# A change to a kernel

A Trainium2 kernel in raw Bass. Each change is traced through the code before it is run; then its result is given, and at the end why.

## The inputs

From the reference program:

~~~python
kernel_name = 'mk_prb_d2_jaxref_r8_09b2d6'
~~~

The reference program's inputs, by name, type and shape:

~~~text
L0_attn_x: float32 [8, 512, 128]
L0_attn_norm_w: float32 [128]
L0_attn_Wq: float32 [128, 128]
L0_attn_Wk: float32 [128, 128]
L0_attn_Wv: float32 [128, 128]
L0_attn_Wqf: float32 [8, 16]
L0_attn_Wkf: float32 [8, 16]
L0_attn_Wout: float32 [256, 128]
L0_ffn_w1_w: float32 [512, 128]
L0_ffn_w1_s: float32 [512]
L0_ffn_w2_w: float32 [512, 128]
L0_ffn_w2_s: float32 [512]
L0_ffn_h1_w: float32 [512, 512]
L0_ffn_h1_s: float32 [512]
L0_ffn_h2_w: float32 [512, 512]
L0_ffn_h2_s: float32 [512]
L0_ffn_w3_w: float32 [128, 512]
L0_ffn_w3_s: float32 [128]
L1_attn_Wq: float32 [128, 128]
L1_attn_bq: float32 [128]
L1_attn_Wk: float32 [128, 128]
L1_attn_bk: float32 [128]
L1_attn_Wv: float32 [128, 128]
L1_attn_bv: float32 [128]
L1_attn_Wo: float32 [128, 128]
L1_attn_bo: float32 [128]
L1_attn_ln_gamma: float32 [128]
L1_attn_ln_beta: float32 [128]
L1_ffn_Wg: float32 [8, 128]
L1_ffn_W1: float32 [8, 128, 512]
L1_ffn_b1: float32 [8, 512]
L1_ffn_W2: float32 [8, 512, 128]
L1_ffn_b2: float32 [8, 128]
~~~

## The kernel

This version passes the check below. Parts that the changes do not touch are left out, as marked.

~~~python
from contextlib import ExitStack
import math
import concourse.bass as bass
from concourse import mybir
F32 = mybir.dt.float32
F32R = mybir.dt.float32r
BF16 = mybir.dt.bfloat16
I32 = mybir.dt.int32
U32 = mybir.dt.uint32
ALU = mybir.AluOpType
ACT = mybir.ActivationFunctionType
AX_X = mybir.AxisListType.X
P = 128
NB, T = 8, 512
FIRST, LAST = 0, NB - 1
NT = T // P
H, D = 16, 8
G, HG = 4, 4
ROWS = 32
FC = 4
E = 8
WIN = 64
WQ = P + WIN
LIN, CAUSAL, SLIDE = range(3)
# ... lines 25 to 32 left out
SLIDE_N = {j: min(WQ, T - P * j) for j in range(NT)}
SLOTS = 4
LOW = 2 * NT * WQ
SENT, PLACED = 3 * 16, HG * 16
SETUP_LOADS, FIRST_LOADS, LATER_LOADS, EXPERT_LOADS = 5, 10, 21, 2
ROUTING = 6
K2 = 2
ROW = P + 2
STRIDE = NB * T + P
TILES = NB * T // P + E - 1
AFTER = E * STRIDE
REGION = AFTER + P * E
NOWHERE = 1 << 16
XB, OB, WB = 8, 4, 4
def tri_units(tag):
    return [f"{tag}{u}" for p in range(H // 2) for u in (f"{2 * p}a", f"{2 * p}b", f"{2 * p + 1}a", f"{2 * p + 1}b", f"_{p}")]
def slide_units(tag):
    return [f"{tag}{h}{u}" for h in range(H) for u in "ab"]
GROUP = 10
PAIRS = G * GROUP
LIN_UNITS, CMAX_UNITS, CAUSAL_UNITS = tri_units("lin"), tri_units("cmax"), tri_units("causal")
SMAX_UNITS, SLIDE_UNITS = slide_units("smax"), slide_units("slide")
HALF = PAIRS // 2
AHEAD, LEAD = 12, 8
def maxima(before):
    sliding = [("smax", n) for n in range(len(SMAX_UNITS))]
    return sliding[:AHEAD] + [("cmax", n) for n in range(PAIRS)] + sliding[AHEAD:] if before else sliding
def scores_by(before, d):
    if not before:
        return 8 + (PAIRS - 8) * d // (len(SMAX_UNITS) - 1)
    return LEAD * d // AHEAD if d < AHEAD else LEAD + 61 * (d + 1 - AHEAD) // 60
def third_at(before):
    return 8 if before else 0
def turned_by(d):
    return {AHEAD + HALF + 2: 0, AHEAD + PAIRS + 2: 1}.get(d)
# ... lines 68 to 73 stand in the diff
        n = a % PAIRS
        if a < PAIRS:
# ... lines 76 to 82 stand in the diff
            a += 1
        units += ["third_layer"] if d == third_at(before) else []
        units += [(SMAX_UNITS if kind == "smax" else CMAX_UNITS)[n]]
        units += ["prefix"] if d == 5 and before else []
        units += ["gatesT"] if (kind, n) == ("cmax", 7) else []
        units += [f"causal_max{turned_by(d)}"] if before and turned_by(d) is not None else []
    while a < 2 * PAIRS:
        units += score(a)
        a += 1
    return units
def slide_order(before, this, after):
    units = []
    for n in range(len(SLIDE_UNITS)):
        units += [SLIDE_UNITS[n]] if this else []
        units += [f"rows{CAUSAL}_2"] if n == 2 and before else []
        units += ["hT1", "xnT1"] if n == 4 and after else []
        units += ["q1", "k1"] if n == 8 and after else []
        units += [f"rows{CAUSAL}_3"] if n == 10 and before else []
        units += ["qm1"] if n == 10 and after else []
        units += [f"cols{CAUSAL}"] if n == 13 and before else []
        units += [f"{which}{c}" for c in range(FC) for which in ("gate", "up")] if n == 14 and after else []
        units += ["mixed_causal"] if n == 18 and before else []
        units += [f"rows{SLIDE}_{SLIDE_TURN[n]}"] if n in SLIDE_TURN and this else []
    return units
def dense_order(this, after):
    units = ["h1_0"] if after else []
    units += [f"rows{SLIDE}_2"] if this else []
    units += ["h1_1", "v1", "h1_2"] if after else []
    units += [f"rows{SLIDE}_3"] if this else []
    units += ["h1_3"] if after else []
    units += [f"cols{SLIDE}"] if this else []
    units += ["h2_0"] if after else []
    units += ["mixed_first"] if this else []
    units += ["h2_1"] if after else []
    units += ["h2_2"] if after else []
# ... lines 118 to 122 left out
def tail_order():
    units, a = ["prefix"], 0
    def score(n):
        return [CAUSAL_UNITS[n]] + ([f"rows{CAUSAL}_{CAUSAL_TURN[n]}"] if n in CAUSAL_TURN else [])
    for n in range(PAIRS):
# ... lines 128 to 131 left out
    for a in range(a, PAIRS):
# ... lines 133 to 137 left out
BANKS = 7
# ... lines 139 to 143 left out
def places_of(units):
    at, done, place = 0, [0] * BANKS, {}
    passed = "h1_1" if "h1_1" in units else f"cols{SLIDE}"
    for unit in units:
        at += -len(units) % BANKS if unit == passed else 0
        place[unit] = at % BANKS, done[at % BANKS]
        done[at % BANKS] += 1
        at += 1
    return place
# ... lines 153 to 172 left out
def build(nc, dram, out):
    with ExitStack() as ctx:
# ... lines 175 to 207 left out
        lg, lgs, ex, exs, gates, rank = (sb(n, [P, NT, E]) for n in ("lg", "lgs", "ex", "exs", "gates", "rank"))
        above, equal = (hrow[:, n:n + 2, :].rearrange("p a (b e) -> p (a b) e", e=E * E) for n in (0, 2))
        m1, gsum, rsum = (sb(n, [P, NT]) for n in ("m1", "gsum", "rsum"))
        gatesT = sb("gatesT_s", [P, T])
        picks, place = sb("picks", [P, NT + 1, K2 * E], BF16), sb("place", [P, NT, K2 * E])
        base, base0 = sb("base", [P, K2 * E]), sb("base0", [P, K2 * E])
        slot, slot_i = sb("slot", [P, NT * K2]), sb("slot_i", [P, NT * K2], U32)
# ... lines 215 to 243 left out
        counts = {
# ... lines 245 to 248 left out
            "divided0": 2 * G, "divided1": G, "divided2": G, "choice_laps": 13,
# ... lines 250 to 254 left out
            "x1_ready": 1, "shifted": 1, "exped": 1, "gated": 1, "picked": 1, "placed": 1, "rows_filled": 2, "gates_filled": 1,
# ... lines 256 to 265 left out
        S = {name: ctx.enter_context(nc.semaphore(name)) for name in counts}
        def due(name, sequence, count):
            (b, ahead), each = sequence, counts[name]
            return b * each + (ahead * each + count)
# ... lines 270 to 277 left out
        def full_sem(run, unit):
            return S[f"full{PLACE[run[0]][unit][0]}"]
        def taken_sem(run, unit):
            return S[f"taken{PLACE[run[0]][unit][0]}"]
        def full_at(run, unit):
            return in_bank(run, unit) + 1
        def taken_at(run, unit):
            return in_bank(run, unit) + 1
        def bank_of(run, unit):
            return bank[PLACE[run[0]][unit][0]]
# ... lines 288 to 302 left out
        def _(sp):
# ... lines 304 to 334 left out
            def split_and_send(run, sequence, name):
# ... lines 336 to 338 left out
                sp.wait_ge(taken_sem(run, name), taken_at(run, name))
# ... lines 340 to 343 left out
            def place_max(run, unit, mrow, to, sem):
                sp.wait_ge(taken_sem(run, unit), taken_at(run, unit))
# ... lines 346 to 353 left out
            def store(run, result_of):
                sp.wait_ge(taken_sem(run, "mixed_causal"), taken_at(run, "mixed_causal"))
# ... lines 356 to 361 left out
            def body(run, before, this, after):
# ... lines 363 to 365 left out
                if this:
                    place_max(run, "slide_max", mrow_s, Q1, "placed_s")
# ... lines 368 to 374 left out
                if after:
                    if this:
                        sp.wait_ge(taken_sem(run, SLIDE_UNITS[-1]), taken_at(run, SLIDE_UNITS[-1]))
# ... lines 378 to 420 left out
        def _(pe):
            def to_bank(run, unit):
                free = in_bank(run, unit)
                if not isinstance(free, int) or free > 0:
                    pe.wait_ge(taken_sem(run, unit), free)
                return bank_of(run, unit)
            def wait_taken(run, unit):
                pe.wait_ge(taken_sem(run, unit), taken_at(run, unit))
            def turn(run, unit, tile, rows=P):
# ... lines 430 to 432 left out
                mm.then_inc(full_sem(run, unit), 1)
            def project(run, unit, w, x):
                pe.matmul(to_bank(run, unit)[:, :], w, x, start=True, stop=True).then_inc(full_sem(run, unit), 1)
            def project_rows(run, unit, x, w, n=P):
# ... lines 437 to 439 left out
                mm.then_inc(full_sem(run, unit), 1)
            def dense(run, unit, w, src, c, parts=range(FC)):
                to = bank_of(run, unit) if parts[0] else to_bank(run, unit)
                for k in parts:
                    mm = pe.matmul(to[:, :], w[:, k, c * P:(c + 1) * P], src[k], start=(k == 0), stop=(k == FC - 1))
                if parts[-1] == FC - 1:
                    mm.then_inc(full_sem(run, unit), 1)
            def scores_into(run, unit, parts):
# ... lines 448 to 450 left out
                mm.then_inc(full_sem(run, unit), 1)
            def q_part(buf, h, a, n):
                return buf[:, h // HG, a:a + n]
            def slide_max(run, n):
# ... lines 455 to 509 left out
            def turn_max(run, unit, mx, last):
                wait_taken(run, last)
                pe.transpose(to_bank(run, unit)[0:mx.shape[1], 0:P], mx, ident[:, :]).then_inc(full_sem(run, unit), 1)
# ... lines 513 to 518 left out
            def mix_causal(run):
# ... lines 520 to 525 left out
                mm.then_inc(full_sem(run, "mixed_causal"), 1)
            def mix_first(run):
# ... lines 528 to 533 left out
                mm.then_inc(full_sem(run, "mixed_first"), 1)
            def third_layer(run):
# ... lines 536 to 539 left out
                        mm = pe.matmul(to[:, t * P:(t + 1) * P], hidden_c[k][:, t * P:(t + 1) * P], w3T[:, k, :], start=(k == 0), stop=(k == FC - 1))
                mm.then_inc(full_sem(run, "third_layer"), 1)
            def prefix(run, now):
                pe.wait_ge(S["picked"], due("picked", now, 1))
                to = to_bank(run, "prefix")
                width = (NT + 1) * K2 * E
                pe.matmul(to[:, 0:width], before_p[:, :], picks[:, :, :].rearrange("p t n -> p (t n)"), start=True, stop=False, skip_group_check=True)
                for t in range(NT):
                    at = (t + 1) * K2 * E
                    mm = pe.matmul(to[:, at:width].rearrange("p (t n) -> p t n", n=K2 * E), ones[:, :],
                                   picks[:, t, :].unsqueeze(1).to_broadcast([P, NT - t, K2 * E]), start=False, stop=t == NT - 1, skip_group_check=True)
                mm.then_inc(full_sem(run, "prefix"), 1)
            def turn_gates(run, sequence):
                pe.wait_ge(S["gated"], due("gated", sequence, 1))
                turn(run, "gatesT", lambda t: gates[:, t, :], rows=E)
            def pairs_stage(run, before):
                _, b = run
                now, previous = (b, 0), (b, -1)
                def linear(n):
                    tri_scores(run, LIN_UNITS, K1, QM, n)
                    if n in LIN_WEIGH:
                        weigh(now, LIN, LIN_WEIGH[n], (SLIDE, previous) if before else None)
                    if n in LIN_TURN:
                        turn_heads(run, now, LIN, LIN_TURN[n])
                def beside_causal(n):
                    if before:
                        causal(run, previous, n)
                    if n == 5:
                        turn_heads(run, now, LIN, 2)
                    if n == 7:
                        weigh(now, LIN, 3)
                    if n == 15:
                        turn_heads(run, now, LIN, 3)
                    if n == 21:
                        turn_attn(run, LIN)
                    if before and n in CAUSAL_WEIGH:
# ... lines 576 to 582 stand in the diff
                a = 0
                for d, (kind, n) in enumerate(maxima(before)):
                    while a < scores_by(before, d):
                        linear(a) if a < PAIRS else beside_causal(a - PAIRS)
                        a += 1
                    if d == third_at(before):
                        if not before:
                            pe.wait_ge(S["w3_scaled"], 1)
                        third_layer(run)
                    if (kind, n) == ("smax", 0):
                        pe.wait_ge(S["slots_q1"], due("slots_q1", now, 16))
                    if (kind, n) == ("cmax", 0):
                        pe.wait_ge(S["slots_k2"], due("slots_k2", previous, PLACED))
                        pe.wait_ge(S["slots_q2"], due("slots_q2", previous, 16))
                    slide_max(run, n) if kind == "smax" else causal_max(run, n)
                    if d == 5 and before:
                        prefix(run, previous)
                    if (kind, n) == ("cmax", 7):
                        turn_gates(run, previous)
                    if before and turned_by(d) is not None:
                        turn_causal_max(run, turned_by(d))
                while a < 2 * PAIRS:
                    beside_causal(a - PAIRS)
                    a += 1
            def slide_stage(run, before, this, after):
                _, b = run
                now, nxt, previous = (b, 0), (b, 1), (b, -1)
                if this:
                    pe.wait_ge(S["placed_s"], due("placed_s", now, PLACED))
                for n in range(len(SLIDE_UNITS)):
                    if this:
                        slide_scores(run, n)
                    if n == 2 and before:
                        turn_heads(run, previous, CAUSAL, 2)
                    if n == 4 and after:
# ... lines 618 to 695 left out
            def tail_stage(run):
                previous = (LAST, 0)
                prefix(run, previous)
# ... lines 699 to 707 left out
                for n in range(PAIRS):
# ... lines 709 to 716 left out
                for a in range(a, PAIRS):
# ... lines 718 to 781 left out
        def _(act):
            def evacuate(run, unit, to, func, scale=1.0, bias=0.0):
                act.wait_ge(full_sem(run, unit), full_at(run, unit))
                return act.activation(to, bank_of(run, unit)[:, :], func, scale=scale, bias=bias)
            def split_hi(run, sequence, name, bias=0.0):
                evacuate(run, name, parts_of[name][0], ACT.Identity, bias=bias).then_inc(S[f"hi_{name}"], 1)
            def probs_from(run, unit, to, func, scale, bias, n=512):
                act.wait_ge(full_sem(run, unit), full_at(run, unit))
                bank = bank_of(run, unit)[:, 0:n]
                if len(to.shape) == 3:
                    bank = bank.rearrange("p (a n) -> p a n", a=2)
                return act.activation(to, bank, func, scale=scale, bias=bias).then_inc(taken_sem(run, unit), 1)
# ... lines 794 to 799 left out
            def tri_unit(run, units, slot, n, func, scale, bias):
                half, u = n % 5 // 2, n % 5
                if u == 4:
                    to = slot.rearrange("p (h n) -> p h n", h=2)[:, :, 1024:PROBS]
                else:
                    to = slot[:, PROBS * half + 512 * (u % 2):PROBS * half + 512 * (u % 2 + 1)]
# ... lines 806 to 809 left out
            def gelu(run, unit, to, scale):
                evacuate(run, unit, to, ACT.Gelu, scale=scale).then_inc(taken_sem(run, unit), 1)
            def linear_stage(run, before):
                now = (run[1], 0)
                for n in range(PAIRS):
# ... lines 815 to 817 left out
                    slot = pair_slot(now, LIN, p) if n % 5 == 0 else slot_of(LIN, p)
                    tri_unit(run, LIN_UNITS, slot, n, ACT.Square, 0.5, 1.0)
# ... lines 820 to 824 left out
            def causal_stage(run, before):
                _, b = run
                now, previous = (b, 0), (b, -1)
                for n in range(PAIRS):
                    if before:
                        slot = pair_slot(previous, CAUSAL, n // 5, (LIN, now)) if n % 5 == 0 else slot_of(CAUSAL, n // 5)
                        tri_unit(run, CAUSAL_UNITS, slot, n, ACT.Exp, SCALE, 0.0)
# ... lines 832 to 835 left out
            def tail_stage(run):
                previous = (LAST, 0)
                for n in range(PAIRS):
                    slot = pair_slot(previous, CAUSAL, n // 5, (SLIDE, previous)) if n % 5 == 0 else slot_of(CAUSAL, n // 5)
                    tri_unit(run, CAUSAL_UNITS, slot, n, ACT.Exp, SCALE, 0.0)
            def slide_stage(run, before, this, after):
# ... lines 842 to 844 left out
                for n in range(len(SLIDE_UNITS)):
                    if this:
                        p, at = n // 4, NT * WQ * (n % 4 // 2) + 2 * WQ * (n % 2)
                        slot = pair_slot(now, SLIDE, p, other) if n % 4 == 0 else slot_of(SLIDE, p)
                        width = WQ + P if n % 2 else 2 * WQ
                        probs_from(run, SLIDE_UNITS[n], slot[:, at:at + width], ACT.Exp, SCALE, 0.0, width)
                    if n == 4 and after:
                        evacuate(run, "hT1", hT[:, :], ACT.Identity, scale=norm_w[:, 0:1]).then_inc(taken_sem(run, "hT1"), 1)
# ... lines 853 to 857 left out
                    if n == 14 and after:
                        for c in range(FC):
                            evacuate(run, f"gate{c}", hidden_a[c], ACT.Silu, scale=s1[:, c:c + 1]).then_inc(taken_sem(run, f"gate{c}"), 1)
            def dense_stage(run, this, after):
# ... lines 862 to 872 left out
                if this:
                    evacuate(run, "hT2", hT[:, :], ACT.Identity, scale=gamma[:, 0:1], bias=beta[:, 0:1]).then_inc(taken_sem(run, "hT2"), 1)
# ... lines 875 to 886 left out
                    act.wait_ge(taken_sem(run, "q2"), taken_at(run, "q2"))
                    act.dma_start(view[2], low.bitcast(F32)).then_inc(S["sent_q2"], 16)
                if after:
# ... lines 890 to 892 left out
                    act.wait_ge(taken_sem(run, "h2_3"), taken_at(run, "h2_3"))
                    act.sem_inc(S["hidden_ready"], 1)
# ... lines 895 to 941 left out
        def _(pool):
            def mask_tri(run, sequence, kind, units, p):
                pair = slot_of(kind, p).rearrange("p (h n) -> p h n", h=2)
                last_unit = units[5 * p + 4]
                pool.wait_ge(taken_sem(run, last_unit), taken_at(run, last_unit))
                for n in range(2):
                    three = pair[:, n, :].rearrange("p (n c) -> p n c", c=256)[:, 0:5:2, 0:P]
                    pool.affine_select(out=three, in_=three, compare_op=ALU.is_ge, fill=0.0, base=0,
                                       pattern=[[0, 3], [1, P]], channel_multiplier=-1)
                last = pair[:, :, TRI_AT[3]:TRI_AT[3] + P]
                pool.affine_select(out=last, in_=last, compare_op=ALU.is_ge, fill=0.0, base=0,
                                   pattern=[[0, 2], [1, P]], channel_multiplier=-1).then_inc(S[f"masked{kind}"], 1)
            def mask_slide(run, p):
                last_unit = SLIDE_UNITS[4 * p + 3]
                pool.wait_ge(taken_sem(run, last_unit), taken_at(run, last_unit))
                tiles = slot_of(SLIDE, p)[:, 0:2 * NT * WQ].rearrange("p (n c) -> p n c", c=WQ)
                near, far = tiles[:, :, 0:WIN], tiles[:, :, P:WQ]
                pool.affine_select(out=near, in_=near, compare_op=ALU.is_ge, fill=0.0, base=0,
                                   pattern=[[0, 2 * NT], [1, WIN]], channel_multiplier=-1)
                pool.affine_select(out=far, in_=far, compare_op=ALU.is_ge, fill=0.0, base=-WIN,
# ... lines 962 to 966 left out
            def add_input(sequence):
                pool.wait_ge(S["xn1"], due("xn1", sequence, 1))
                pool.tensor_tensor(xa[:, :, :], x_in[:, :, :], xn[:, :, :], ALU.add).then_inc(S["xa_ready"], 1)
            def fill_rows(now):
# ... lines 971 to 973 left out
                pool.tensor_copy(rows[:, :, :, 0:P], xn[:, :, :].unsqueeze(2).to_broadcast([P, NT, K2, P])).then_inc(S["rows_filled"], 1)
                pool.tensor_copy(rows[:, :, :, P + 1].bitcast(I32), token[:, :].unsqueeze(2).to_broadcast([P, NT, K2])).then_inc(S["rows_filled"], 1)
                pool.wait_ge(S["rows_filled"], due("rows_filled", now, 2))
                pool.tensor_scalar(token[:, :], token[:, :], float(T), None, ALU.add).then_inc(S["token_laps"], 1)
                pool.wait_ge(S["token_laps"], due("token_laps", now, 1))
            def send_row(now, n):
                if n == 0:
                    pool.wait_ge(S["gates_filled"], due("gates_filled", now, 1))
                    pool.wait_ge(S["placed"], due("placed", now, 1))
                pool.indirect_dma_start(out=sorted_rows, out_offset=bass.IndirectOffsetOnAxis(ap=slot_i[:, n:n + 1], axis=0),
# ... lines 984 to 987 left out
            def add_tile(i):
# ... lines 989 to 994 left out
                pool.indirect_dma_start(out=out.rearrange("b t d -> (b t) d"),
                                        out_offset=bass.IndirectOffsetOnAxis(ap=tile_rows[:, i % XB, P + 1:P + 2].bitcast(U32), axis=0),
                                        in_=tile_out[:, i % OB, :], in_offset=None, bounds_check=NB * T - 1, oob_is_err=False,
                                        compute_op=ALU.add).then_inc(S[f"tile_added{i % OB}"], 16)
            def body(run, before, this, after):
# ... lines 1000 to 1018 left out
                pool.tensor_tensor(y[:, :, :], x1[:, :, :], bo1[:, :].unsqueeze(1).to_broadcast([P, NT, P]), ALU.add)\
                    .then_inc(S["y_init"], 1)
                pool.wait_ge(S["shifted"], due("shifted", now, 1))
                pool.tensor_tensor(ex[:, :, :], euler[:, :, :], lgs[:, :, :], ALU.pow).then_inc(S["exped"], 1)
                fill_rows(now)
            def set_routing():
                pool.iota(counted[:, 0:NT], [[P, NT]], base=0, channel_multiplier=1).then_inc(S["routing_set"], 1)
# ... lines 1026 to 1029 left out
                for k in range(K2):
                    last = pool.iota(counted[:, E * k:E * (k + 1)], [[STRIDE, E]], base=REGION * k, channel_multiplier=0)
# ... lines 1032 to 1034 left out
                pool.tensor_copy(base[:, :], counted[:, 0:K2 * E]).then_inc(S["routing_set"], 1)
                pool.wait_ge(S["routing_set"], 4)
                pool.iota(counted[:, :], [[1, K2 * TILES]], base=0, channel_multiplier=0)
                pool.memset(picks[:, NT, :], 0.0)
# ... lines 1039 to 1042 left out
                pool.affine_select(out=before_p[:, :], in_=ones[:, :], compare_op=ALU.is_gt, fill=0.0, base=0,
# ... lines 1044 to 1062 left out
            pool.tensor_tensor(w3T[:, :, :], w3T[:, :, :], s3.unsqueeze(1).to_broadcast([P, FC, P]), ALU.mult).then_inc(S["w3_scaled"], 1)
# ... lines 1064 to 1078 left out
        def _(dve):
            def lap(name, sequence, n, ins):
                ins.then_inc(S[name], 1)
                dve.wait_ge(S[name], due(name, sequence, n))
            def stats(sequence, nth, src, eps_inner):
                for t in range(NT):
                    last = dve.bn_stats(bn[:, t, :], src[:, t, :])
                lap(f"norm{nth}_laps", sequence, 1, last)
                for t in range(NT):
                    last = dve.bn_aggr(mv[:, t, :], bn[:, t, :])
                lap(f"norm{nth}_laps", sequence, 2, last)
                dve.tensor_scalar(pw[:, 0, :], mv[:, :, 1], EPS_LN, None, ALU.add)
                dve.tensor_scalar(pw[:, 1, :], mv[:, :, 1], 1.0 + eps_inner, eps_inner * EPS_LN, ALU.mult, ALU.add)\
                    .then_inc(S[f"stats{nth}"], 1)
            def normalize(sequence, nth, src):
                for n, to, name in ((1, hrow, "hrow"), (0, xn, "xn")):
                    dve.wait_ge(S[f"powered{nth}"], due(f"powered{nth}", sequence, 2 - n))
                    for t in range(NT):
                        last = dve.tensor_scalar(to[:, t, :], src[:, t, :], mv[:, t, 0:1], rs[:, n, t:t + 1], ALU.subtract, ALU.mult)
# ... lines 1098 to 1101 left out
            def take(run, unit, to, view=lambda x: x[:, :]):
                dve.wait_ge(full_sem(run, unit), full_at(run, unit))
                dve.tensor_copy(to, view(bank_of(run, unit))).then_inc(taken_sem(run, unit), 1)
            def split_lo(run, sequence, name, bias=None):
                high, low = parts_of[name]
                dve.wait_ge(S[f"hi_{name}"], due(f"hi_{name}", sequence, 1))
                if bias is None:
                    ins = dve.tensor_tensor(low, bank_of(run, name)[:, :], high.bitcast(F32), ALU.subtract)
                else:
                    ins = dve.scalar_tensor_tensor(out=low, in0=bank_of(run, name)[:, :], scalar=bias, in1=high.bitcast(F32),
                                                   op0=ALU.add, op1=ALU.subtract)
                ins.then_inc(taken_sem(run, name), 1)
            def v_heads(bank):
                return bank[:, :].rearrange("p (n d) -> p n d", d=D)
            def row_max(run, unit, parts):
                dve.wait_ge(full_sem(run, unit), full_at(run, unit))
                beside = masked[PLACE[run[0]][unit][0]]
                for to, at, mask in parts:
                    n = mask.shape[1]
                    last = dve.tensor_tensor_reduce(beside[:, at:at + n], bank_of(run, unit)[:, at:at + n], mask, 1.0, NEG, ALU.add, ALU.max, to)
                last.then_inc(taken_sem(run, unit), 1)
            def slide_max(run, n):
# ... lines 1124 to 1142 left out
            def negate_max(run, unit, mrow):
                dve.wait_ge(full_sem(run, unit), full_at(run, unit))
                dve.tensor_scalar(mrow[:, :], bank_of(run, unit)[0:mrow.shape[0], 0:P], -1.0, None, ALU.mult).then_inc(taken_sem(run, unit), 1)
            def copy_heads(sequence, kind, g):
                dve.wait_ge(S[f"heads_out{kind}"], due(f"heads_out{kind}", sequence, g + 1))
                dve.tensor_copy(ot[:, g % 2, :], heads[:, :]).then_inc(S[f"heads_copied{kind}"], 1)
            def divide_rows(run, sequence, kind, g):
                unit = f"rows{kind}_{g}"
                dve.wait_ge(full_sem(run, unit), full_at(run, unit))
                rows_in = bank_of(run, unit)[:, :].rearrange("p (t i r) -> p t i r", t=NT, r=ROWS)
                if kind == LIN:
                    lap("divided0", sequence, 2 * g + 1, dve.tensor_scalar(den[:, :, :], rows_in[:, :, :, D], EPS_LIN, None, ALU.add))
                    lap("divided0", sequence, 2 * g + 2, dve.reciprocal(rden[:, :, :], den[:, :, :]))
                else:
                    lap(f"divided{kind}", sequence, g + 1, dve.reciprocal(rden[:, :, :], rows_in[:, :, :, D]))
                to = attn[:, :, HG * D * g:HG * D * (g + 1)].rearrange("p t (i d) -> p t i d", d=D)
                dve.tensor_tensor(to, rows_in[:, :, :, 0:D], rden[:, :, :].unsqueeze(3).to_broadcast([P, NT, HG, D]), ALU.mult)\
                    .then_inc(taken_sem(run, unit), 1)
            def mask_middle(run, p):
                last_unit = SLIDE_UNITS[4 * p + 3]
                dve.wait_ge(taken_sem(run, last_unit), taken_at(run, last_unit))
                middle = slot_of(SLIDE, p)[:, 0:2 * NT * WQ].rearrange("p (n c) -> p n c", c=WQ)[:, :, WIN:P]
                dve.tensor_tensor(middle, middle, slide_top[:, :].unsqueeze(1).to_broadcast([P, 2 * NT, WIN]), ALU.min).then_inc(S["slide_middle"], 1)
            def by_expert(x):
                return x.rearrange("p t (k e) -> p t k e", e=E)
            def shift_logits(run, now):
                dve.wait_ge(taken_sem(run, "logits"), taken_at(run, "logits"))
                lap("choice_laps", now, 1, dve.tensor_reduce(m1[:, :], lg[:, :, :], AX_X, ALU.max))
                dve.tensor_tensor(lgs[:, :, :], lg[:, :, :], m1[:, :].unsqueeze(2).to_broadcast([P, NT, E]), ALU.subtract).then_inc(S["shifted"], 1)
            def choose_experts(now):
                other, own = lg[:, :, :].unsqueeze(2).to_broadcast([P, NT, E, E]), lg[:, :, :].unsqueeze(3).to_broadcast([P, NT, E, E])
                above4, equal4 = (x[:, :, :].rearrange("p t (e j) -> p t e j", j=E) for x in (above, equal))
                dve.tensor_tensor(above4, other, own, ALU.is_gt)
                lap("choice_laps", now, 2, dve.tensor_tensor(equal4, other, own, ALU.is_equal))
                lap("choice_laps", now, 3, dve.tensor_tensor(equal[:, :, :], equal[:, :, :], earlier[:, :].unsqueeze(1).to_broadcast([P, NT, E * E]), ALU.mult))
                lap("choice_laps", now, 4, dve.tensor_tensor(above[:, :, :], above[:, :, :], equal[:, :, :], ALU.add))
                lap("choice_laps", now, 5, dve.tensor_reduce(rank[:, :, :], above4, AX_X, ALU.add))
                for k in range(K2):
# ... lines 1181 to 1208 stand in the diff
            def list_tiles():
                def lap_list(n, ins):
                    ins.then_inc(S["list_laps"], 1)
                    dve.wait_ge(S["list_laps"], n)
                KE, KT, J = K2 * E, K2 * TILES, TILES - E + 2
                at = 0
                views = []
                for size in (KE, J, KT, KE * J, KE, K2 * E * E, KE, KE, KE, KT * E, KT, KT):
                    views.append(work[:, at:at + size])
                    at += size
                assert at <= WB * T
                n_rows, steps, tile_no, more, tiles, befores, starts, ends, jumps, done, expert, row = views
                def by_k(x):
                    return x.rearrange("p (k e) -> p k e", k=K2)
                dve.tensor_copy(tile_no, counted[:, :])
                lap_list(1, dve.tensor_tensor(n_rows, base[:, :], base0[:, :], ALU.subtract))
                lap_list(2, dve.tensor_scalar(steps, tile_no[:, 0:J], float(P), None, ALU.mult))
                lap_list(3, dve.tensor_tensor(more.rearrange("p (n j) -> p n j", j=J), n_rows.unsqueeze(2).to_broadcast([P, KE, J]),
                                              steps.unsqueeze(1).to_broadcast([P, KE, J]), ALU.is_gt))
                lap_list(4, dve.tensor_reduce(tiles, more.rearrange("p (n j) -> p n j", j=J), AX_X, ALU.add))
                four = befores.rearrange("p (k e j) -> p k e j", k=K2, j=E)
                lap_list(5, dve.tensor_tensor(four, by_k(tiles).unsqueeze(2).to_broadcast([P, K2, E, E]),
                                              earlier[:, :].rearrange("p (e j) -> p e j", j=E).unsqueeze(1).to_broadcast([P, K2, E, E]), ALU.mult))
                lap_list(6, dve.tensor_reduce(by_k(starts), four, AX_X, ALU.add))
                dve.tensor_tensor(ends, starts, tiles, ALU.add)
                lap_list(7, dve.tensor_scalar(jumps, tiles, -float(P), float(STRIDE), ALU.mult, ALU.add))
                past = done.rearrange("p (k i e) -> p k i e", k=K2, e=E)
                lap_list(8, dve.tensor_tensor(past, tile_no[:, 0:TILES].unsqueeze(1).unsqueeze(3).to_broadcast([P, K2, TILES, E]),
                                              by_k(ends).unsqueeze(2).to_broadcast([P, K2, TILES, E]), ALU.is_ge))
                lap_list(9, dve.tensor_reduce(by_k(expert), past, AX_X, ALU.add))
                lap_list(10, dve.tensor_scalar(expert, expert, float(E - 1), None, ALU.min))
                dve.tensor_copy(list_e[:, :], expert)
                lap_list(11, dve.tensor_tensor(past, past, by_k(jumps).unsqueeze(2).to_broadcast([P, K2, TILES, E]), ALU.mult))
                lap_list(12, dve.tensor_reduce(by_k(row), past, AX_X, ALU.add))
                lap_list(13, dve.scalar_tensor_tensor(out=row, in0=tile_no, scalar=float(P), in1=row, op0=ALU.mult, op1=ALU.add))
                lap_list(14, dve.tensor_scalar(row[:, TILES:KT], row[:, TILES:KT], float(REGION - P * TILES), None, ALU.add))
                lap_list(15, dve.tensor_copy(list_r[:, :], row))
                dve.sem_inc(S["lists_ready"], 1)
            def stage_tile(i):
                if i == 0:
                    dve.wait_ge(S["expert_weights"], 16 * EXPERT_LOADS)
                if i >= WB:
                    dve.wait_ge(S["tile_out_full"], i - WB + 1)
                e = dve.value_load(list_e[0:1, i:i + 1], min_val=0, max_val=E - 1)
                dve.tensor_copy(w_in[:, i % WB, :].unsqueeze(1), W1[:, bass.ds(e, 1), :])
                dve.tensor_copy(tile_b1[:, i % WB, :].unsqueeze(1), b1[:, :].rearrange("p (e c) -> p e c", c=FC)[:, bass.ds(e, 1), :])
                dve.tensor_copy(w_out[:, i % WB, :].unsqueeze(1), W2[:, :, :, :].rearrange("p e c n -> p e (c n)")[:, bass.ds(e, 1), :])\
                    .then_inc(S["tile_staged"], 1)
            def take_xT(i):
                dve.wait_ge(S["tile_turned"], i + 1)
                dve.tensor_copy(tile_xT[:, i % 2, :], tile_xT_bank(i)).then_inc(S["tile_xT_ready"], 1)
            def add_mixed(run, sequence):
                dve.wait_ge(S["y_init"], due("y_init", sequence, 1))
                dve.wait_ge(full_sem(run, "mixed_causal"), full_at(run, "mixed_causal"))
                dve.tensor_tensor(y[:, :, :], bank_of(run, "mixed_causal")[:, :].rearrange("p (t n) -> p t n", n=P), y[:, :, :], ALU.add)\
                    .then_inc(taken_sem(run, "mixed_causal"), 1)
            def gate(run, c):
                dve.wait_ge(taken_sem(run, f"gate{c}"), taken_at(run, f"gate{c}"))
                dve.wait_ge(full_sem(run, f"up{c}"), full_at(run, f"up{c}"))
                dve.scalar_tensor_tensor(out=hidden_a[c], in0=bank_of(run, f"up{c}")[:, :], scalar=s2[:, c:c + 1],
                                         in1=hidden_a[c], op0=ALU.mult, op1=ALU.mult).then_inc(taken_sem(run, f"up{c}"), 1)
            def take_gates(run):
                take(run, "gatesT", gatesT[0:E, :], lambda x: x[0:E, :])
# ... lines 1272 to 1279 stand in the diff
                        divide_rows(run, now, LIN, LIN_TURN[a])
                    if a == PAIRS + 5:
                        divide_rows(run, now, LIN, 2)
                    if a == PAIRS + 15:
                        divide_rows(run, now, LIN, 3)
                    if a == PAIRS + 21:
# ... lines 1286 to 1292 stand in the diff
                a = 0
                for d, (kind, n) in enumerate(maxima(before)):
                    while a < scores_by(before, d):
                        beside_scores(a)
                        a += 1
                    if d == third_at(before):
                        dve.wait_ge(S["xa_ready"], due("xa_ready", now, 1))
                        dve.wait_ge(full_sem(run, "third_layer"), full_at(run, "third_layer"))
# ... lines 1301 to 1306 stand in the diff
                    if (kind, n) == ("cmax", 7):
                        take_gates(run)
                    if before and turned_by(d) is not None:
                        negate_max(run, f"causal_max{turned_by(d)}", mrow_c[turned_by(d)])
                while a < 2 * PAIRS:
                    beside_scores(a)
                    a += 1
            def slide_stage(run, before, this, after):
                _, b = run
                now, nxt, previous = (b, 0), (b, 1), (b, -1)
                if after and this:
                    normalize(nxt, 1, x_in)
                for n in range(len(SLIDE_UNITS)):
                    if n == 5 and before:
                        divide_rows(run, previous, CAUSAL, 2)
                    if n == 6 and after:
                        take(run, "xnT1", xnT[:, :])
                    if n == 8 and before:
                        copy_heads(previous, CAUSAL, 3)
                    if n == 9 and after:
                        split_lo(run, nxt, "q1")
                        split_lo(run, nxt, "k1")
                    if n == 12 and before:
                        divide_rows(run, previous, CAUSAL, 3)
                    if n == 12 and after:
                        split_lo(run, nxt, "qm1")
                    if n == 15 and before:
                        take(run, f"cols{CAUSAL}", attnT[:, CAUSAL, :])
                    if n in (14, 22, 31) and this:
                        copy_heads(now, SLIDE, (n - 14) // 8)
                    if n == 16 and after:
                        for c in range(FC):
                            gate(run, c)
                    if n in (18, 26) and this:
                        divide_rows(run, now, SLIDE, (n - 18) // 8)
                    if n == 19 and before:
                        add_mixed(run, previous)
                    if n % 4 == 2 and n > 2 and this:
                        mask_middle(run, n // 4 - 1)
                if this:
                    mask_middle(run, H // 2 - 1)
            def dense_stage(run, this, after):
                _, b = run
                now, nxt = (b, 0), (b, 1)
                if this:
                    divide_rows(run, now, SLIDE, 2)
                    copy_heads(now, SLIDE, 3)
                if after:
                    take(run, "v1", V1[:, :, :, 0:D].rearrange("p t h d -> p (t h) d"), v_heads)
                if this:
                    divide_rows(run, now, SLIDE, 3)
                    take(run, f"cols{SLIDE}", attnT[:, SLIDE, :])
                    dve.wait_ge(full_sem(run, "mixed_first"), full_at(run, "mixed_first"))
                    dve.tensor_tensor(x1[:, :, :], bank_of(run, "mixed_first")[:, :].rearrange("p (t n) -> p t n", n=P), xs[:, :, :], ALU.add)\
                        .then_inc(taken_sem(run, "mixed_first"), 1)
                    dve.wait_ge(taken_sem(run, "mixed_first"), taken_at(run, "mixed_first"))
                    dve.sem_inc(S["x1_ready"], 1)
                    stats(now, 2, x1, EPS_LN)
                    normalize(now, 2, x1)
                    split_lo(run, now, "k2", bk1[:, 0:1])
                    split_lo(run, now, "q2", bq1[:, 0:1])
                    take(run, "xnT2", xnT[:, :])
                    dve.wait_ge(full_sem(run, "v2"), full_at(run, "v2"))
                    dve.tensor_tensor(V2[:, :, :, 0:D], bank_of(run, "v2")[:, :].rearrange("p (t h d) -> p t h d", t=NT, d=D),
                                      bv1[:, :].rearrange("p (h d) -> p h d", d=D).unsqueeze(1).to_broadcast([P, NT, H, D]), ALU.add)\
                        .then_inc(taken_sem(run, "v2"), 1)
                    take(run, "logits", lg[:, :, :], lambda x: x[:, 0:NT * E].rearrange("p (t e) -> p t e", e=E))
                    shift_logits(run, now)
# ... lines 1375 to 1383 stand in the diff
                        copy_heads(previous, CAUSAL, n // 10 - 1)
                    if n in CAUSAL_TURN:
                        divide_rows(run, previous, CAUSAL, CAUSAL_TURN[n])
                for n in range(PAIRS):
                    while a < tail_scores_by(n):
                        beside_scores(a)
                        a += 1
                    causal_max(run, n)
                    if n == 7:
                        take_gates(run)
                    if n == HALF + 2:
                        negate_max(run, "causal_max0", mrow_c[0])
                for a in range(a, PAIRS):
                    if a == 12:
                        negate_max(run, "causal_max1", mrow_c[1])
                        list_tiles()
                    beside_scores(a)
                divide_rows(run, previous, CAUSAL, 2)
                copy_heads(previous, CAUSAL, 3)
                divide_rows(run, previous, CAUSAL, 3)
                take(run, f"cols{CAUSAL}", attnT[:, CAUSAL, :])
                add_mixed(run, previous)
            dve.memset(heads[:, :], 0.0)
            dve.memset(mx_c[:, :], 0.0)
            dve.memset(mx_s[:, :], 0.0)
            dve.memset(K1[:, 0:H // 2, :].bitcast(F32), 0.0).then_inc(S["keys1_cleared"], 1)
            dve.wait_ge(S["setup_weights"], 16 * SETUP_LOADS)
            dve.wait_ge(S["setup_pe"], 1)
            dve.tensor_tensor(bdm, bank[0][:, 0:P], blocks, ALU.mult).then_inc(S["setup_dve"], 1)
            dve.wait_ge(S["cleared"], 1)
            dve.wait_ge(S["setup_pe"], 2)
            dve.tensor_copy(wqm[:, :], bank[0][:, P:2 * P]).then_inc(S["setup_done"], 1)
            first_stats((0, 0))
            normalize((0, 0), 1, x_in)
            dve.wait_ge(S["first_weights"], 16 * FIRST_LOADS)
            dve.tensor_copy(causal_neg[:, T - P:T], causal_f)
            dve.tensor_scalar(slide_top[:, :], slide_f[:, WIN:P], -1.0, HUGE, ALU.is_ge, ALU.mult)
# ... lines 1421 to 1480 left out
~~~

## The check

Each version is built for the chip and then run in the instruction-level simulator with its race detector on. The run must end, and the outputs must be finite and agree with the reference within bounds. A version can fail by a data race, a semaphore race, a deadlock, NaN or inf, wrong values, a read of memory that it has not written, or a refusal by the build. The simulator fills memory that was never written with NaN and refuses most reads of bytes that still belong to an earlier tile.

## Change 1, to the kernel above

~~~diff
--- before.py
+++ after.py
@@ -68,6 +68,8 @@
 LIN_WEIGH, LIN_TURN = {16: 0, 26: 1, 36: 2}, {23: 0, 33: 1}
 CAUSAL_WEIGH, CAUSAL_TURN = {16: 0, 26: 1, 36: 2}, {23: 0, 33: 1}
 SLIDE_WEIGH, SLIDE_TURN = {12: 0, 20: 1, 30: 2}, {17: 0, 25: 1}
+def turned_at(before):
+    return 31 if before else 0
 def pairs_order(before):
     units, a = [], 0
     def score(a):
@@ -76,7 +78,7 @@
             return [LIN_UNITS[n]] + ([f"rows{LIN}_{LIN_TURN[n]}"] if n in LIN_TURN else [])
         return ([CAUSAL_UNITS[n]] if before else []) + ([f"rows{LIN}_2"] if n == 5 else []) + ([f"rows{LIN}_3"] if n == 15 else []) +\
             ([f"cols{LIN}"] if n == 21 else []) + ([f"rows{CAUSAL}_{CAUSAL_TURN[n]}"] if before and n in CAUSAL_TURN else []) +\
-            (["slide_max"] if n == 31 else [])
+            (["slide_max"] if n == turned_at(before) else [])
     for d, (kind, n) in enumerate(maxima(before)):
         while a < scores_by(before, d):
             units += score(a)
@@ -576,7 +578,7 @@
                         weigh(previous, CAUSAL, CAUSAL_WEIGH[n], (LIN, now))
                     if before and n in CAUSAL_TURN:
                         turn_heads(run, previous, CAUSAL, CAUSAL_TURN[n])
-                    if n == 31:
+                    if n == turned_at(before):
                         turn_max(run, "slide_max", mx_s[:, :], SMAX_UNITS[-1])
                 pe.wait_ge(S["slots_k1"], due("slots_k1", now, PLACED))
                 pe.wait_ge(S["slots_qm1"], due("slots_qm1", now, 16))
@@ -1181,28 +1183,27 @@
                     last = dve.tensor_scalar(picks[:, 0:NT, E * k:E * (k + 1)], rank[:, :, :], float(k), None, ALU.is_equal)
                 last.then_inc(S["picked"], 1)
                 dve.wait_ge(S["picked"], due("picked", now, 1))
+            def place_rows(run, now):
+                wide = by_expert(place[:, :, :])
+                dve.wait_ge(full_sem(run, "prefix"), full_at(run, "prefix"))
+                prefix = bank_of(run, "prefix")[:, 0:(NT + 1) * K2 * E].rearrange("p (t n) -> p t n", t=NT + 1)
+                lap("choice_laps", now, 6, dve.tensor_tensor(place[:, :, :], prefix[:, 0:NT, :], base[:, :].unsqueeze(1).to_broadcast([P, NT, K2 * E]), ALU.add))
+                dve.tensor_tensor(base[:, :], prefix[:, NT, :], base[:, :], ALU.add).then_inc(taken_sem(run, "prefix"), 1)
+                lap("choice_laps", now, 7, dve.tensor_tensor(place[:, :, :], place[:, :, :], picks[:, 0:NT, :], ALU.mult))
+                lap("choice_laps", now, 8, dve.tensor_reduce(slot[:, :].rearrange("p (t k) -> p t k", k=K2), wide, AX_X, ALU.add))
+                lap("choice_laps", now, 9, dve.tensor_copy(slot_i[:, :], slot[:, :]))
+                dve.sem_inc(S["placed"], 1)
             def weigh_experts(now):
                 wide, flat = by_expert(place[:, :, :]), by_expert(picks[:, 0:NT, :])
                 dve.wait_ge(S["exped"], due("exped", now, 1))
-                lap("choice_laps", now, 6, dve.scalar_tensor_tensor(out=exs[:, :, :], in0=rank[:, :, :], scalar=1.5, in1=ex[:, :, :], op0=ALU.is_lt, op1=ALU.mult))
-                lap("choice_laps", now, 7, dve.tensor_reduce(gsum[:, :], exs[:, :, :], AX_X, ALU.add))
-                lap("choice_laps", now, 8, dve.reciprocal(rsum[:, :], gsum[:, :]))
+                lap("choice_laps", now, 10, dve.scalar_tensor_tensor(out=exs[:, :, :], in0=rank[:, :, :], scalar=1.5, in1=ex[:, :, :], op0=ALU.is_lt, op1=ALU.mult))
+                lap("choice_laps", now, 11, dve.tensor_reduce(gsum[:, :], exs[:, :, :], AX_X, ALU.add))
+                lap("choice_laps", now, 12, dve.reciprocal(rsum[:, :], gsum[:, :]))
                 dve.tensor_tensor(gates[:, :, :], exs[:, :, :], rsum[:, :].unsqueeze(2).to_broadcast([P, NT, E]), ALU.mult).then_inc(S["gated"], 1)
                 dve.wait_ge(S["gated"], due("gated", now, 1))
-                lap("choice_laps", now, 9, dve.tensor_tensor(wide, flat, gates[:, :, :].unsqueeze(2).to_broadcast([P, NT, K2, E]), ALU.mult))
+                lap("choice_laps", now, 13, dve.tensor_tensor(wide, flat, gates[:, :, :].unsqueeze(2).to_broadcast([P, NT, K2, E]), ALU.mult))
                 dve.wait_ge(S["rows_filled"], due("rows_filled", now, 2))
                 dve.tensor_reduce(rows[:, :, :, P], wide, AX_X, ALU.add).then_inc(S["gates_filled"], 1)
-            def place_rows(run, now):
-                wide = by_expert(place[:, :, :])
-                dve.wait_ge(S["gates_filled"], due("gates_filled", now, 1))
-                dve.wait_ge(full_sem(run, "prefix"), full_at(run, "prefix"))
-                prefix = bank_of(run, "prefix")[:, 0:(NT + 1) * K2 * E].rearrange("p (t n) -> p t n", t=NT + 1)
-                lap("choice_laps", now, 10, dve.tensor_tensor(place[:, :, :], prefix[:, 0:NT, :], base[:, :].unsqueeze(1).to_broadcast([P, NT, K2 * E]), ALU.add))
-                dve.tensor_tensor(base[:, :], prefix[:, NT, :], base[:, :], ALU.add).then_inc(taken_sem(run, "prefix"), 1)
-                lap("choice_laps", now, 11, dve.tensor_tensor(place[:, :, :], place[:, :, :], picks[:, 0:NT, :], ALU.mult))
-                lap("choice_laps", now, 12, dve.tensor_reduce(slot[:, :].rearrange("p (t k) -> p t k", k=K2), wide, AX_X, ALU.add))
-                lap("choice_laps", now, 13, dve.tensor_copy(slot_i[:, :], slot[:, :]))
-                dve.sem_inc(S["placed"], 1)
             def count_pads(run):
                 dve.wait_ge(taken_sem(run, "prefix"), taken_at(run, "prefix"))
                 dve.tensor_scalar(pad_i[:, :], base[:, :], lane[:, 0:1], None, ALU.add).then_inc(S["pads_counted"], 1)
@@ -1272,8 +1273,6 @@
             def pairs_stage(run, before, after):
                 _, b = run
                 now, previous = (b, 0), (b, -1)
-                if before:
-                    weigh_experts(previous)
                 def beside_scores(a):
                     n = a % PAIRS
                     if a in LIN_TURN:
@@ -1286,7 +1285,7 @@
                         take(run, f"cols{LIN}", attnT[:, LIN, :])
                     if a >= PAIRS and n in CAUSAL_TURN and before:
                         divide_rows(run, previous, CAUSAL, CAUSAL_TURN[n])
-                    if a == PAIRS + 31:
+                    if a == PAIRS + turned_at(before):
                         negate_max(run, "slide_max", mrow_s)
                         if after:
                             first_stats((b, 1))
@@ -1301,6 +1300,8 @@
                         dve.sem_inc(S["third_added"], 1)
                         dve.tensor_tensor(xs[:, :, :], bank_of(run, "third_layer")[:, :].rearrange("p (t n) -> p t n", n=P), xa[:, :, :], ALU.add)\
                             .then_inc(taken_sem(run, "third_layer"), 1)
+                        if before:
+                            weigh_experts(previous)
                     slide_max(run, n) if kind == "smax" else causal_max(run, n)
                     if d == 5 and before:
                         place_rows(run, previous)
@@ -1375,9 +1376,9 @@
                     choose_experts(now)
             def tail_stage(run):
                 previous = (LAST, 0)
-                weigh_experts(previous)
                 place_rows(run, previous)
                 count_pads(run)
+                weigh_experts(previous)
                 a = 0
                 def beside_scores(n):
                     if n in (18, 28, 38):
~~~

### Trace

1. Diff, in order.
   - `turned_at(before)` is new: 31 or 0.
   - `pairs_order` and the PE `beside_causal` place `slide_max` by it (a PSUM bank plus its full/taken pair).
   - `place_rows` is defined earlier. It loses `wait_ge(S["gates_filled"])` and its `choice_laps` become 6..9 (buffers `place`, `base`, `slot`, `slot_i`).
   - `weigh_experts` laps become 10..13 (`exs`, `gsum`, `rsum`, `gates`, `place`, `rows`).
   - DVE `pairs_stage` calls `weigh_experts(previous)` after the third-layer add at d = 8, not at the start.
   - DVE `negate_max` and `first_stats((b, 1))` move with `turned_at`.
   - DVE tail: `place_rows`, `count_pads`, then `weigh_experts`.

2. `turned_at` without a previous block. PAIRS = 4*10 = 40. `maxima(False)` has 32 entries and `scores_by(False, d)` = 8 + 32*d//31: d=0 gives 8, d=15 gives 23, d=31 gives 40. So scores 0..39 are traced, then `slide_max(31)`, and only then a = 40. Is the turn ahead of the last maximum? No. `turn_max` waits for `SMAX_UNITS[-1]` taken, and DVE takes that unit at d=31, before a = 40 calls `negate_max`.

3. Do the order list and the engines agree? In the list, a = 40 gives n = 0, so `slide_max` comes before `rows0_2` (n=5). PE: `beside_causal(0)` runs the turn, and the n == 5 work follows. DVE: a == 40 negates, and a == 45 divides. The number of units is unchanged, so the `-len(units) % BANKS` padding keeps its value. Every bank index and ordinal comes from the same list. For before = True, 31 stays: last d = 71 gives 8 + 61*60//60 = 69, and a = 71 follows. It agrees.

4. Does the early turn overwrite live data? `place_max(run, "slide_max", mrow_s, Q1, ...)` writes max rows into Q1. The Q1 maxima have all completed by then. The printed linear call uses `K1, QM`, not Q1. PE slide scores wait for `placed_s`. Closed on those lines.

5. `first_stats((b, 1))` in block 0 now runs at a = 40, not 71. It needs the next x_in. Its body and the SP load are left out. `negate_max` precedes it, so an SP queue sitting in `place_max` is released first. `mv` and `rs` have their next printed use in `normalize(nxt, 1, x_in)`. Nothing printed shows the load depending on DVE work at a = 45..61. No cycle is shown.

6. Lap counts. Per block: `shift_logits` 1, `choose_experts` 2..5, `place_rows` 6..9, `weigh_experts` 10..13, total 13 = `"choice_laps": 13`. Runtime order is dense stage (1..5), then next run d=5 (6..9), then d=8 (10..13). In the tail, `place_rows` again precedes `weigh_experts`. Each `due` equals what has been issued at that point, so no wait can be met by another increment and none starves.

7. `place` is shared. In block b, `place_rows` writes it (6), multiplies (7), reduces into `slot` (8) and copies (9), each lapped. The weighting overwrites `place` only at lap 13, so `slot` no longer needs it. Across blocks the last reader is the reduce that raises `gates_filled`. The next writer is lap 6 of the next block on the same DVE queue, which the Trainium skill's PSUM page calls strict FIFO, and many laps that wait for later DVE increments lie between. The removed `gates_filled` wait is covered for this hazard.

8. Inputs of the moved weighting: `rank` and `ex` are next rewritten in the dense stage. Pool's `pow` for the next block waits for `shifted`, which DVE raises after weighting. `picks` is only read. `gates` feeds `turn_gates` at ("cmax", 7), d = 19, behind `gated`; DVE weighs at d = 8 and takes at d = 19. In order.

9. Does Pool deadlock? `send_row(now, 0)` waits for `gates_filled`, now raised only after DVE passes `xa_ready` and the third-layer full. Is `add_input` behind that send? It reads the first norm in `xn`, written by `normalize(nxt, 1, x_in)` in the preceding run's slide stage. `normalize(now, 2, x1)` overwrites `xn` in that run's dense stage. The passing values therefore require `add_input` before that, in the earlier run, so `xa_ready` is already met. `exped` and `rows_filled` of the previous block are likewise raised in the preceding body.

10. Does third_layer need Pool's masks? By d = 8 only 8*8//12 = 5 scores have been issued, all of linear pair 0. Linear weighing starts at 16. Pool held until d = 8 therefore blocks nothing PE needs to reach third_layer. In the tail, the weighting needs only `exped` and `rows_filled`. No cycle.

11. `slot_i`, the subtlest place. Previously `weigh_experts` waited `rows_filled` for the block before `place_rows` rewrote `slot_i`. Now lap 9 runs ahead of that wait. The readers are the eight indirect DMAs of the block before, issued by Pool a whole run earlier. Is their offset read ordered before the new copy? Pool issues them before its later slide masks, if the left-out body keeps that order; PE weighs after the masks, and DVE waits for the slide rows. That chain covers a read done while Pool generates descriptors. Software descriptors are computed by the Q7 cores, says the Trainium skill on DMA. It would not cover a read held until DMA completion. Where completion is awaited (fill_rows) is left out, so the point stays a risk rather than a finding.

12. `base` and tail: `base` is updated with the prefix taken increment, and `count_pads` waits for that increment. `list_tiles` comes much later and reads `base`. Its order is unchanged, and `slot_i` is complete when `placed` rises after lap 9.

13. Weighing: the schedule lists, laps, `place` reuse and Pool waits all close. The riskiest new access is the earlier `slot_i` rewrite. The nearest closing line is the DVE wait for the slide rows behind Pool's masks, conditional on left-out lines. A data race there is the main alternative; the forecast is a pass.

Verdict before the run: it passes the check (chance of passing: 66 in 100).

### Result

The version failed with a data race.

~~~text
RaceCondition: Single-core race (core 0)
WRITE(slot_i) without proper synchronization with prior op READ(slot_i) that updates rows_sent to 16, but this WRITE only waited on rows_sent >= 0.
Prior Instruction I-14145 :  PL DMACopy out=[dt.float32@sorted_rows_set:[[130, 69632], [1, 130]]] in=[dt.float32@rows_set:[[1040, 128], [1, 130]], dt.uint32@slot_i_set:[[8, 128], [1, 1]], R[Pool_last_index_14143]] queue=qPoolDynamic mode=Copy oob_is_err=True cce_op=AluOpType.bypass single_packet=False ant_dge_precooked=False  update:S[rows_sent]+=16
Current Instruction I-16273 : DVE TensorCopy wait:S[choice_laps]>=21 out=[dt.uint32@slot_i_set:[[8, 128], [1, 8]]] in=[dt.float32@slot_set:[[8, 128], [1, 8]]]  update:S[choice_laps]++1
~~~

## Trying a fix

Step 11 names it. DVE's `slot_i` copy waits for `choice_laps` 21, block 1's lap 8 (13 + 8), while Pool's DMA reads `slot_i` and raises `rows_sent` to 16. Lap 9 must wait for `rows_filled` again; `fill_rows` likely awaits the sends before overwriting their source `rows`.

~~~diff
--- before.py
+++ after.py
@@ -1192,4 +1192,5 @@
                 lap("choice_laps", now, 7, dve.tensor_tensor(place[:, :, :], place[:, :, :], picks[:, 0:NT, :], ALU.mult))
                 lap("choice_laps", now, 8, dve.tensor_reduce(slot[:, :].rearrange("p (t k) -> p t k", k=K2), wide, AX_X, ALU.add))
+                dve.wait_ge(S["rows_filled"], due("rows_filled", now, 2))
                 lap("choice_laps", now, 9, dve.tensor_copy(slot_i[:, :], slot[:, :]))
                 dve.sem_inc(S["placed"], 1)
~~~

The kernel before the change made this same wait ahead of the `slot_i` copy, so it should carry the completed sends to DVE again, in the tail too. The count is unchanged, and its Pool copies belong to the preceding body, so no new cycle is expected. The risk left is a fault the first one hid: a left-out Pool order around `gates_filled`, or the earlier `first_stats`. Neither shows in the printed lines. Chance of passing: 87 in 100.

The patched version passed the check.

The run confirms that the restored `rows_filled` wait before lap 9 orders the `slot_i` copy in the simulator; the patched version was not run on a chip. It cures the fault, and the change stays. That `fill_rows` awaits the sends remains a guess at left-out lines, though the pass agrees with it. The patch holds lap 9, and the DVE work queued behind it, until both of the block's copies into `rows` are done. The wait need not be on `rows_filled`, as the try has it: a DVE wait ahead of lap 9 for the full `rows_sent` count of the earlier block's sends would order the copy directly.

## Why change 1 failed

The deciding rule comes from the message: with no drain or barrier between, the offset read of an indirect DMA counts as open until a wait has covered the DMA's completion increment. The Trainium skill's DMA page likewise names the completion semaphore as the ordering that an author has. Before the change, `weigh_experts` met the `rows_filled` wait ahead of `place_rows`. That the offsets are read far before completion is only an inference from descriptors being computed by the Q7 cores, so harm on a chip is unclear.

The trace in hindsight. Step 11 went wrong, although it found the right buffer, the right pair and the displaced `rows_filled` wait. It accepted a chain through Pool's slide masks, DVE and PE, which holds if an indirect DMA's offset read ends when Pool has generated descriptors. It noted that the chain would fail for a read held until completion, then called this "a risk rather than a finding". None of the printed waits in that chain is on `rows_sent`, the increment of the DMAs that read `slot_i`.

Step 7 is right for `place`, but it closed the removed `gates_filled` wait for that buffer alone. Step 13 then ranked the race below a pass. The recounted scores (5 at d = 8, 69 at the last maximum, 40 without a previous block) and the 13 laps hold, and the patched version passed with them unchanged.

To carry over. When a reordering moves a write to an offset buffer ahead of a wait, check that a wait fed by the completion increment of the earlier indirect DMAs still precedes the write; later compute work on the issuing engine is not that wait.
